# A change to a kernel

A Trainium2 kernel in raw Bass. Each change is traced through the code before it is run; then its result is given, and at the end why.

## The inputs

The reference program's inputs, by name, type and shape:

~~~text
L0_attn_x: float32 [8, 512, 128]
L0_attn_Wq: float32 [128, 128]
L0_attn_bq: float32 [128]
L0_attn_Wk: float32 [128, 128]
L0_attn_bk: float32 [128]
L0_attn_Wv: float32 [128, 128]
L0_attn_bv: float32 [128]
L0_attn_Wo: float32 [128, 128]
L0_attn_bo: float32 [128]
L0_ffn_Ws1: float32 [128, 512]
L0_ffn_bs1: float32 [512]
L0_ffn_Ws2: float32 [256, 128]
L0_ffn_bs2: float32 [128]
L0_ffn_We1: float32 [12, 128, 768]
L0_ffn_be1: float32 [12, 768]
L0_ffn_We2: float32 [12, 384, 128]
L0_ffn_be2: float32 [12, 128]
L0_ffn_Wr: float32 [128, 12]
L0_ffn_br: float32 [12]
L1_attn_ln1_g: float32 [128]
L1_attn_ln1_b: float32 [128]
L1_attn_Wq: float32 [128, 1024]
L1_attn_Wk: float32 [128, 1024]
L1_attn_Wv: float32 [128, 1024]
L1_attn_Wo: float32 [1024, 128]
L1_attn_ln2_g: float32 [128]
L1_attn_ln2_b: float32 [128]
L1_attn_Wf1: float32 [128, 512]
L1_attn_Wf2: float32 [512, 128]
L1_ffn_W_fc: float32 [512, 128]
L1_ffn_ln_w: float32 [512]
L1_ffn_ln_b: float32 [512]
L1_ffn_W_proj: float32 [128, 512]
L2_attn_keys: float32 [1, 512, 128]
L2_attn_values: float32 [1, 512, 128]
L2_attn_Wq_w: float32 [128, 128]
L2_attn_Wq_b: float32 [128]
L2_attn_Wk_w: float32 [128, 128]
L2_attn_Wk_b: float32 [128]
L2_attn_Wv_w: float32 [128, 128]
L2_attn_Wv_b: float32 [128]
L2_ffn_gate_w: float32 [12, 128]
L2_ffn_expert_bias: float32 [12]
L2_ffn_w1: float32 [8, 256, 128]
L2_ffn_w2: float32 [8, 128, 256]
L3_attn_w_qkv: float32 [128, 384]
L3_attn_b_qkv: float32 [384]
L3_attn_a_q: float32 [8, 16]
L3_attn_b_q: float32 [16, 8]
L3_attn_a_v: float32 [8, 16]
L3_attn_b_v: float32 [16, 8]
L3_attn_w_proj: float32 [128, 128]
L3_attn_b_proj: float32 [128]
L3_ffn_w_freq_real: float32 [128, 128]
L3_ffn_w_freq_imag: float32 [128, 128]
L3_ffn_bias: float32 [128]
~~~

## The kernel

This version passes the check below. Parts that the changes do not touch are left out, as marked.

~~~python
from contextlib import ExitStack
import concourse.bass as bass
import numpy as np
from concourse import mybir
F32 = mybir.dt.float32
BF16 = mybir.dt.bfloat16
U32 = mybir.dt.uint32
ALU = mybir.AluOpType
ACT = mybir.ActivationFunctionType
AX = mybir.AxisListType
P = 128
B = 8
T = 512
NT = T // P
H = 16
HD = P // H
GH = 4
NG = H // GH
LN_EPS = 1e-5
MASKED = -1e30
DECAY_ROWS = 4
PARTS = 3
MAX_ROW = 96
class Flag:
    def __init__(self, sem, per, lead=1, first=0):
        self.sem, self.per, self.lead, self.first = sem, per, lead, first
    def upto(self, turn, k):
        return turn * self.per + (self.lead * self.per + k)
    def wait(self, engine, turn, k=None):
        engine.wait_ge(self.sem, self.upto(turn, self.per if k is None else k))
class Chain:
    def __init__(self, signal, engine, turn):
        self.flag, self.engine, self.turn, self.n = signal, engine, turn, 0
# ... lines 34 to 37 left out
    def wait(self):
        self.flag.wait(self.engine, self.turn, self.n)
    def end(self):
        assert self.n == self.flag.per, (self.n, self.flag.per)
class Stage:
    def __init__(self, nc, ctx, tag):
        self.nc, self.ctx, self.tag, self.flags, self.sems = nc, ctx, tag, [], []
    def sb(self, name, shape, dt=F32):
        return self.ctx.enter_context(self.nc.sbuf_tensor(f"{self.tag}_{name}", shape, dt))
    def ps(self, name, shape):
        return self.ctx.enter_context(self.nc.psum_tensor(f"{self.tag}_{name}", shape, F32))
# ... lines 49 to 51 left out
    def flag(self, name, per, lead=1, first=0):
        s = Flag(self.sem(name), per, lead, first)
        self.flags.append(s)
        return s
    def credit(self):
        with self.nc.Block() as block:
            @block.sync
            def _(sp):
                for s in self.flags:
                    if s.lead + s.first:
                        sp.sem_inc(s.sem, (s.lead + s.first) * s.per)
# ... lines 63 to 69 left out
def stand(engine, passed):
    engine.sem_inc(passed, 1)
def turns(engine, n):
    return engine.Fori(0, n)
def batch(array, b):
    return array[:, bass.ds(b, 1), :, :].rearrange("p a t d -> p (a t) d")
class Load:
    def __init__(self, m, G, src, normalised=True, affine=None):
# ... lines 78 to 80 left out
        self.psX = m.ps("psX", [P, T])
# ... lines 82 to 85 left out
    def scalar(self, e, b):
        self.turned.wait(e, b - 1)
        self.x_kept.wait(e, b - 1)
        x = batch(self.src, b)
        if not self.normalised:
            e.activation(self.xs[:], x, ACT.Copy).then_inc(self.xs_ready.sem, 1)
            return
        for t in range(NT):
            last = e.activation(self.xs[:, t, :], x[:, t, :], ACT.Identity,
                                scale=self.G.rstd[:, bass.ds(b, 1), t], bias=self.G.shift[:, bass.ds(b, 1), t])
        last.then_inc(self.xs_ready.sem, 1)
    def pool(self, e, b):
        self.xs_ready.wait(e, b)
        e.tensor_copy(batch(self.src, b), self.xs[:]).then_inc(self.x_kept.sem, 1)
# ... lines 100 to 105 left out
    def vector(self, e, b, users):
        self.turned.wait(e, b)
        for s in users:
            s.wait(e, b - 1)
        out, turned = self.xT[:].rearrange("d (p t) -> d t p", t=NT), self.psX[:].rearrange("d (t p) -> d t p", t=NT)
        if self.affine is None:
            e.tensor_copy(out, turned).then_inc(self.xT_ready.sem, 1)
        else:
            gain, offset = self.affine
            e.tensor_scalar(out, turned, gain[:, 0:1], offset[:, 0:1], ALU.mult, ALU.add)\
             .then_inc(self.xT_ready.sem, 1)
# ... lines 117 to 126 left out
    def vector(self, e, b, row):
        self.summed.wait(e, b)
        stand(e, self.passed)
        for t in range(NT):
            last = e.bn_stats(self.stats[:, t, :], row[:, t, :])
        last.then_inc(self.stat.sem, 1)
        self.stat.wait(e, b)
        stand(e, self.passed)
        for t in range(NT):
            last = e.bn_aggr(self.mv[:, t, :], self.stats[:, t, :])
        last.then_inc(self.aggregated.sem, 1)
        self.aggregated.wait(e, b)
        e.tensor_copy(batch(self.G.mv, b), self.mv[:]).then_inc(self.mv_kept.sem, 1)
    def finish(self, e, sem):
        G = self.G
        self.mv_kept.wait(e, B - 1)
        rstd, shift = G.rstd[:, 0:B, :], G.shift[:, 0:B, :]
        e.tensor_scalar(rstd, G.mv[:, 0:B, :, 1], LN_EPS, None, ALU.add).then_inc(sem, 1)
        e.wait_ge(sem, 1)
        e.tensor_tensor(rstd, rstd, G.minus_half[:, 0:B, :], ALU.pow).then_inc(sem, 1)
        e.wait_ge(sem, 2)
        e.tensor_tensor(shift, G.mv[:, 0:B, :, 0], rstd, ALU.mult).then_inc(sem, 1)
        e.wait_ge(sem, 3)
        e.tensor_scalar(shift, shift, -1.0, None, ALU.mult).then_inc(sem, 1)
        e.wait_ge(sem, 4)
class Globals:
    pass
def setup(nc, ctx, a):
    G = Globals()
    m = Stage(nc, ctx, "g")
    G.X = m.sb("X", [P, B + 1, NT, P])
    G.X1 = m.sb("X1", [P, B + 1, NT, P])
    G.mv = m.sb("mv", [P, B + 1, NT, 2])
    G.rstd = m.sb("rstd", [P, B + 1, NT])
    G.shift = m.sb("shift", [P, B + 1, NT])
    G.minus_half = m.sb("minus_half", [P, B + 1, NT])
    G.ident = m.sb("ident", [P, P])
    G.identb = m.sb("identb", [P, P], BF16)
    loaded, filled = m.sem("loaded"), m.sem("filled")
    with nc.Block() as block:
        @block.sync
        def _(sp):
            sp.dma_start(G.ident[:], a["c_ident"]).then_inc(loaded, 16)
            sp.dma_start(G.X[:, 0:B, :, :], a["L0_attn_x"].rearrange("b (p t) d -> p b t d", t=NT)).then_inc(loaded, 16)
            sp.wait_ge(loaded, 32)
        @block.gpsimd
        def _(pool):
            pool.memset(G.rstd[:], 1.0)
            pool.memset(G.X[:, B, :, :], 0.0)
            pool.memset(G.X1[:, B, :, :], 0.0)
            pool.memset(G.mv[:, B, :, :], 0.0)
            pool.memset(G.shift[:], 0.0)
            pool.memset(G.minus_half[:], -0.5).then_inc(filled, 1)
        @block.vector
        def _(dve):
            dve.wait_ge(loaded, 32)
            dve.tensor_copy(G.identb[:], G.ident[:]).then_inc(filled, 1)
    return G
def project(nc, G, tag, src, n, q=None, k=None, v=None, normalised=True):
    with ExitStack() as ctx:
        m = Stage(nc, ctx, tag)
        load = Load(m, G, src, normalised)
        sides = [s for s in (q, k) if s]
        loaded, prepared = m.sem("loaded"), m.sem("prepared")
        nload = 0
        for i, s in enumerate(sides):
            s["W"] = m.sb(f"W{i}", [P, P])
            s["bias"] = m.sb(f"bias{i}", [P, 1])
            s["sbias"] = m.sb(f"sbias{i}", [P, 1])
# ... lines 196 to 202 stand in the diff
            s["mixed"] = m.flag(f"mixed{i}", 1)
            s["full_ready"] = m.flag(f"full_ready{i}", 1)
# ... lines 205 to 212 stand in the diff
            bvc = m.sb("bvc", [P, 1])
            psV = m.ps("psV", [P, NT, P])
            vraw = m.sb("vraw", [P, T]) if v["mix"] else None
            v_projected = m.flag("v_projected", 1)
            v_raw_ready = m.flag("v_raw_ready", 1)
            v_mixed = m.flag("v_mixed", 1)
            v_added = m.flag("v_added", 1)
            v_ready = m.flag("v_ready", 1)
# ... lines 221 to 226 stand in the diff
                for s in sides:
                    sp.dma_start(s["W"][:], s["w"]).then_inc(loaded, 16)
                    sp.dma_start(s["bias"][:], s["b"].rearrange("(p a) -> p a", a=1)).then_inc(loaded, 16)
                if v:
                    sp.dma_start(Wv[:], v["w"]).then_inc(loaded, 16)
# ... lines 232 to 254 stand in the diff
                        act.activation(vraw[:], psV[:].rearrange("p t d -> p (t d)"), ACT.Identity,
                                       bias=bvc[:, 0:1]).then_inc(v_raw_ready.sem, 1)
                    for s in sides:
                        if s["mix"] is not None:
                            s["projected"].wait(act, b)
                            s["mixed"].wait(act, b - 1)
                            act.activation(s["raw"][:], s["ps"][:], ACT.Identity,
                                           bias=s["bias"][:, 0:1]).then_inc(s["raw_ready"].sem, 1)
                            s["mixed"].wait(act, b)
                            kw = dict(scale=s["scale"])
                        else:
                            s["projected"].wait(act, b)
# ... lines 267 to 290 stand in the diff
                        pe.matmul(s["ps"][:], s["W"][:], xT[:], start=True, stop=True)\
                          .then_inc(s["projected"].sem, 1)
                    if v:
                        v_added.wait(pe, b - 1)
                        if v["mix"] is None:
                            for t in range(NT):
                                last = pe.matmul(psV[:, t, :], xT[:, t * P:(t + 1) * P], Wv[:],
                                                 start=True, stop=True)
                            last.then_inc(v_projected.sem, 1)
                        else:
                            pe.matmul(psV[:].rearrange("p t d -> p (t d)"), Wv[:], xT[:], start=True, stop=True)\
                              .then_inc(v_projected.sem, 1)
                            v_raw_ready.wait(pe, b)
                            for t in range(NT):
                                last = pe.matmul(psV[:, t, :], vraw[:, t * P:(t + 1) * P], v["mix"][:],
                                                 start=True, stop=True)
                            last.then_inc(v_mixed.sem, 1)
                    for s in sides:
                        if s["mix"] is not None:
                            s["raw_ready"].wait(pe, b)
# ... lines 311 to 316 stand in the diff
                for s in sides:
                    dve.tensor_scalar(s["sbias"][:], s["bias"][:], s["scale"], None, ALU.mult)\
                       .then_inc(prepared, 1)
# ... lines 320 to 326 stand in the diff
                        if v["mix"] is None:
                            dve.tensor_tensor(out, psV[:], bv[:].unsqueeze(1).broadcast_to([P, NT, P]), ALU.add)\
                               .then_inc(v_added.sem, 1)
                        else:
                            dve.tensor_copy(out, psV[:]).then_inc(v_added.sem, 1)
# ... lines 332 to 354 stand in the diff
        m = Stage(nc, ctx, tag)
        KC = 1 if shared_keys else 2
        QS = Stacked(m, "QS", 2).tiles
        KS = Stacked(m, "KS", KC).tiles
        VA = [m.sb(f"VA{i}", [P, NT, H, 32]) for i in range(KC)]
        PT = [m.sb(f"PT{i}", [P, GH, T]) for i in range(2)]
        negmax = [m.sb(f"negmax{i}", [P, GH, NT]) for i in range(2)]
        mrest = m.sb("mrest", [NT * GH, P])
        mparts = m.sb("mparts", [NT * GH, PARTS, P], BF16)
        Osb = m.sb("Osb", [P, T])
        rden = m.sb("rden", [P, NT, GH, 1])
        masks = m.sb("masks", [P, 2, P], BF16)
        psA = [m.ps(f"psA{i}", [P, T]) for i in range(3)]
        psB = [m.ps(f"psB{i}", [P, T]) for i in range(3)]
        psO = m.ps("psO", [P, T])
        psT = m.ps("psT", [P, T])
        queries_in = m.flag("queries_in", 16 * PARTS * PARTS)
        keys_in = m.flag("keys_in", 16 * PARTS * PARTS)
        values_in = m.flag("values_in", 1)
        row_scores = m.flag("row_scores", 16)
        maxed = m.flag("maxed", 16)
        max_turned = m.flag("max_turned", 1)
        max_split = m.flag("max_split", 4)
        max_in = m.flag("max_in", 16 * PARTS)
        col_scores = m.flag("col_scores", 16)
        exped = m.flag("exped", 16)
        weighted = m.flag("weighted", 4, lead=5)
        out_copied = m.flag("out_copied", 1, first=-1)
        out_turned = m.flag("out_turned", 1, lead=2, first=-1)
        out_scaled = m.flag("out_scaled", 2, lead=3, first=-1)
        constant = m.sem("constant")
        cleared = m.sem("cleared")
        m.credit()
        def tokens(t):
            return slice(t * P, (t + 1) * P)
        BANK = [0, 1, 2] * 4 + [0, 1, 0, 2]
        def before(n):
            return max(k for k in range(n - 16, n) if BANK[k % 16] == BANK[n])
        with nc.Block() as block:
            @block.gpsimd
            def _(pool):
                for tile in QS + KS:
                    pool.memset(tile[:], 0.0)
                pool.memset(O[:, B + 1, :, :], 0.0)
                for tile in VA:
                    last = pool.memset(tile[:], 0.0)
                last.then_inc(cleared, 1)
            @block.sync
            def _(sp):
                sp.wait_ge(cleared, 1)
                if causal:
                    for tile in QS:
                        sp.dma_start(tile[0:DECAY_ROWS, :, :], a["c_qdecay"]).then_inc(constant, 16)
                    for tile in KS:
                        sp.dma_start(tile[0:DECAY_ROWS, :, :], a["c_kdecay"]).then_inc(constant, 16)
# ... lines 410 to 412 left out
            def _(dve):
                dve.wait_ge(cleared, 1)
                for tile in KS:
                    dve.memset(tile[MAX_ROW:MAX_ROW + PARTS, :, :], 1.0)
                for tile in VA:
                    dve.memset(tile[:, :, :, HD:HD + 1], 1.0)
                dve.memset(psO[:], 1.0)
        def slots(body):
            def walk(engine):
                with engine.Fori(0, B - 2, 2) as b:
                    for i in range(2):
                        body(engine, b + i, i, False, False)
                for i in range(2):
                    body(engine, B - 2 + i, i, i == 1, i == 1)
            return walk
        with nc.Block() as block:
            @block.sync
            def _(sp):
                def load(b, i, first=False):
                    if not first:
                        col_scores.wait(sp, 4 * (b - 2) + 3)
                    for j in range(PARTS):
                        for row, src in stack_rows(qparts, b, True, j):
                            sp.dma_start(QS[i][row:row + HD, :, :], src).then_inc(queries_in.sem, 16)
                        if not shared_keys:
                            for row, src in stack_rows(kparts, b, False, j):
                                sp.dma_start(KS[i][row:row + HD, :, :], src).then_inc(keys_in.sem, 16)
                if shared_keys:
                    for j in range(PARTS):
                        for row, src in stack_rows(kparts, 0, False, j):
                            sp.dma_start(KS[0][row:row + HD, :, :], src).then_inc(keys_in.sem, 16)
                load(0, 0, True)
                def max_rows(b, i, g):
                    for j, steps in enumerate((1, 3, 4)):
                        max_split.wait(sp, 4 * b + g, steps)
                        dst = QS[i][MAX_ROW + j:MAX_ROW + j + 1, GH * g:GH * g + GH, :]
                        sp.dma_start(dst, mparts[:, j, :]).then_inc(max_in.sem, 16)
                def body(sp, b, i, last, _):
                    max_rows(b, i, 0)
                    if not last:
                        load(b + 1, (i + 1) % 2)
                    for g in range(1, NG):
                        max_rows(b, i, g)
                slots(body)(sp)
            @block.gpsimd
            def _(pool):
                if shared_keys:
                    src = Vc[:, 0, :, :].rearrange("p t (h d) -> p t h d", d=HD)
                    pool.tensor_copy(VA[0][:, :, :, 0:HD], src).then_inc(values_in.sem, 1)
                else:
                    def body(pool, b, i, last, _):
                        weighted.wait(pool, 4 * (b - 2) + 3)
                        src = Vc[:, bass.ds(b, 1), :, :].rearrange("p a t (h d) -> p (a t) h d", d=HD)
                        pool.tensor_copy(VA[i][:, :, :, 0:HD], src).then_inc(values_in.sem, 1)
                    slots(body)(pool)
            @block.tensor
            def _(pe):
# ... lines 470 to 535 left out
                def body(pe, b, i, last, _):
                    for g in range(NG):
                        G4 = 4 * b + g
                        ahead = not (last and g >= 2)
                        end = last and g == NG - 1
                        ai, ag = (i, g + 2) if g < 2 else ((i + 1) % 2, g - 2)
                        if g == 2 and ahead:
                            operands(b + 1)
                        if g == 0 and not shared_keys:
                            values_in.wait(pe, b)
                        for u in range(units):
                            if u == 2:
                                turn_out(G4 - 1, end)
                            if u < units - 1:
                                following = (G4, i, g, u + 1)
                            elif not end:
                                following = (G4 + 1, i if g < NG - 1 else (i + 1) % 2, (g + 1) % NG, 0)
                                max_in.wait(pe, G4 + 1)
                            else:
                                following = None
                            for hh in range(GH):
                                if following:
                                    columns(*following, hh)
                                if ahead:
                                    rows(G4 + 2, ai, ag, u, hh)
                                if u == 0 and hh == 1 and not end:
                                    turn_max(G4 + 1, (g + 1) % 2)
                                if hh == 1:
                                    weigh(G4, i, g, u)
                    if last:
                        turn_out(4 * b + 3, True)
                slots(body)(pe)
            @block.scalar
            def _(act):
# ... lines 570 to 573 left out
                def body(act, b, i, last, _):
                    for g in range(NG):
                        G4 = 4 * b + g
                        for u in range(units):
                            N = T - u * P if causal else T
                            weighted.wait(act, G4, u - 1)
                            for hh in range(GH):
                                n = GH * u + hh
                                col_scores.wait(act, G4, n + 1)
                                act.activation(PT[u % 2][:, hh, 0:N], psB[BANK[n]][:, 0:N], ACT.Exp)\
                                   .then_inc(exped.sem, 1)
                                if n == 2:
                                    copy_out(act, G4 - 1)
                    if last:
                        copy_out(act, 4 * b + 3)
                slots(body)(act)
            @block.vector
            def _(dve):
# ... lines 592 to 599 left out
                def split_max(G4, step):
# ... lines 601 to 605 left out
                    else:
                        max_split.wait(dve, G4, step)
                        if step == 1:
                            made = dve.tensor_tensor(mrest[:], rows16, mparts[:, 0, :], ALU.subtract)
                        elif step == 2:
                            made = dve.tensor_copy(mparts[:, 1, :], mrest[:])
                        else:
                            made = dve.tensor_tensor(mparts[:, 2, :], mrest[:], mparts[:, 1, :], ALU.subtract)
                    made.then_inc(max_split.sem, 1)
                def scale_out(b, g, G4, step):
                    turned = psT[:].rearrange("p (t h c) -> p t h c", t=NT, h=GH)
                    if step == 0:
                        out_turned.wait(dve, G4)
                        dve.reciprocal(rden[:], turned[:, :, :, HD:HD + 1]).then_inc(out_scaled.sem, 1)
                    else:
                        out_scaled.wait(dve, G4, 1)
                        dst = O[:, bass.ds(b + 1, 1), :, GH * HD * g:GH * HD * (g + 1)]\
                            .rearrange("p a t (h d) -> p (a t) h d", d=HD)
                        dve.tensor_tensor(dst, turned[:, :, :, 0:HD], rden[:].broadcast_to([P, NT, GH, HD]),
# ... lines 625 to 630 left out
                def body(dve, b, i, last, _):
                    for g in range(NG):
                        G4 = 4 * b + g
                        for n in range(units * GH):
                            if not (last and g >= 2):
                                maximum(G4 + 2, g % 2, n)
                            if 2 <= n < 6 and not (last and g == NG - 1):
                                split_max(G4 + 1, n - 2)
                            if n in (10, 12):
                                scale_out(b if g else b - 1, (g - 1) % NG, G4 - 1, (n - 10) // 2)
                    if last:
                        for step in range(2):
                            scale_out(b, 3, 4 * b + 3, step)
                slots(body)(dve)
def attention_output(nc, G, tag, a, O, w, bias):
    with ExitStack() as ctx:
# ... lines 647 to 651 left out
        psT = m.ps("psT", [P, T])
        psY = m.ps("psY", [P, NT, P])
# ... lines 654 to 663 left out
        with nc.Block() as block:
# ... lines 665 to 671 left out
            def _(pool):
                if w is not None:
                    pool.wait_ge(loaded, 32)
                with turns(pool, B) as b:
# ... lines 676 to 678 left out
                        pool.tensor_tensor(base[:], x, bo[:].unsqueeze(1).broadcast_to([P, NT, P]), ALU.add)\
                            .then_inc(base_ready.sem, 1)
                    else:
                        pool.tensor_tensor(base[:], x, x, ALU.add).then_inc(base_ready.sem, 1)
                post.finish(pool, finished)
            @block.scalar
            def _(act):
                def fetch(b):
                    turned.wait(act, b - 1)
                    act.activation(os_[:], batch(O, b + 1), ACT.Copy).then_inc(copied.sem, 1)
                fetch(0)
                with turns(act, B) as b:
                    fetch(b + 1)
                    if w is not None:
                        projected.wait(act, b - 1)
                        act.activation(oT[:], psT[:], ACT.Copy).then_inc(oT_ready.sem, 1)
            @block.tensor
            def _(pe):
                if w is not None:
                    pe.wait_ge(loaded, 32)
                def turn(b):
                    copied.wait(pe, b)
                    if w is not None:
                        oT_ready.wait(pe, b - 1)
                    else:
                        post.summed.wait(pe, b - 1)
                    for t in range(NT):
                        last = pe.transpose(psT[:, t * P:(t + 1) * P], os_[:, t, :], G.ident[:])
                    last.then_inc(turned.sem, 1)
                turn(0)
                with turns(pe, B) as b:
                    turn(b + 1)
                    if w is not None:
                        post.summed.wait(pe, b - 1)
                        for t in range(NT):
                            last = pe.matmul(psY[:, t, :], oT[:, t:T:NT], W[:], start=True, stop=True)
                        last.then_inc(projected.sem, 1)
            @block.vector
            def _(dve):
                with turns(dve, B) as b:
                    base_ready.wait(dve, b)
                    x = batch(G.X, b)
                    if w is not None:
                        projected.wait(dve, b)
                        dve.tensor_tensor(x, psY[:], base[:], ALU.add).then_inc(post.summed.sem, 1)
                    else:
                        turned.wait(dve, b)
                        dve.tensor_tensor(x, psT[:].rearrange("p (t c) -> p t c", t=NT), base[:], ALU.add)\
                           .then_inc(post.summed.sem, 1)
                    post.vector(dve, b, x)
def attention_stage(nc, G, tag, a, kind):
    scale = float(np.float32(1.0) / np.sqrt(np.float32(HD)))
    with ExitStack() as ctx:
        m = Stage(nc, ctx, tag)
# ... lines 733 to 740 stand in the diff
            v = dict(w=a["L0_attn_Wv"], b=a["L0_attn_bv"], relu=False, mix=None, out=Vc)
            project(nc, G, tag + "p", G.X, B, q, k, v)
            attend(nc, G, tag + "a", a, qparts, kparts, Vc, O, True, False)
            attention_output(nc, G, tag + "o", a, O, a["L0_attn_Wo"], a["L0_attn_bo"])
        elif kind == "cross":
            q = dict(w=a["L2_attn_Wq_w"], b=a["L2_attn_Wq_b"], scale=scale, func=ACT.Relu, mix=None, parts=qparts)
            k = dict(w=a["L2_attn_Wk_w"], b=a["L2_attn_Wk_b"], scale=1.0, func=ACT.Relu, mix=None, parts=kparts)
            v = dict(w=a["L2_attn_Wv_w"], b=a["L2_attn_Wv_b"], relu=True, mix=None, out=Vc)
            KV = m.sb("KV", [P, 3, NT, P])
            spare = m.sem("spare")
            kv_in = m.sem("kv_in")
            ctx.callback(m.retire)
            with nc.Block() as block:
                @block.sync
                def _(sp):
                    for i, name in enumerate(("L2_attn_keys", "L2_attn_values")):
                        sp.dma_start(KV[:, i, :, :], a[name].rearrange("a (p t) d -> p (a t) d", t=NT))\
                          .then_inc(kv_in, 16)
                    sp.wait_ge(kv_in, 32)
                @block.gpsimd
                def _(pool):
                    pool.memset(KV[:, 2, :, :], 0.0).then_inc(spare, 1)
            project(nc, G, tag + "k", KV[:, 0:2, :, :], 1, k=k, normalised=False)
            project(nc, G, tag + "v", KV[:, 1:3, :, :], 1, v=v, normalised=False)
            project(nc, G, tag + "p", G.X, B, q=q)
            attend(nc, G, tag + "a", a, qparts, kparts, Vc, O, False, True)
            attention_output(nc, G, tag + "o", a, O, None, None)
        else:
            mixes = lora(nc, G, m, a)
            ctx.callback(m.retire)
            q = dict(w=a["L3_wq"], b=a["L3_bq"], scale=scale, func=ACT.Identity, mix=mixes[0], parts=qparts)
            k = dict(w=a["L3_wk"], b=a["L3_bk"], scale=1.0, func=ACT.Identity, mix=None, parts=kparts)
            v = dict(w=a["L3_wv"], b=a["L3_bv"], relu=False, mix=mixes[1], out=Vc)
            project(nc, G, tag + "p", G.X, B, q, k, v)
            attend(nc, G, tag + "a", a, qparts, kparts, Vc, O, False, False)
            attention_output(nc, G, tag + "o", a, O, a["L3_attn_w_proj"], a["L3_attn_b_proj"])
def lora(nc, G, m, a):
    LORA_SCALE = 2.0
    R = 16
    A = [m.sb(f"A{i}", [R, P]) for i in range(2)]
    Bm = [m.sb(f"B{i}", [R, P]) for i in range(2)]
    blocks = m.sb("blocks", [P, P])
    out = [m.sb(f"mix{i}", [P, P]) for i in range(2)]
    loaded, made, masked, added = m.sem("l_in"), m.sem("l_mm"), m.sem("l_mask"), m.sem("l_add")
    with ExitStack() as ctx:
        ps = [ctx.enter_context(nc.psum_tensor(f"{m.tag}_psL{i}", [P, T], F32)) for i in range(2)]
        with nc.Block() as block:
            @block.sync
            def _(sp):
                sp.dma_start(blocks[:], a["c_blocks"]).then_inc(loaded, 16)
                for i, side in enumerate("qv"):
                    sp.dma_start(A[i][:].rearrange("r (h d) -> r h d", h=H),
                                 a[f"L3_a{side}T"].unsqueeze(1).broadcast_to([R, H, HD])).then_inc(loaded, 16)
                    sp.dma_start(Bm[i][:].rearrange("r (h d) -> r h d", h=H),
                                 a[f"L3_attn_b_{side}"].unsqueeze(1).broadcast_to([R, H, HD])).then_inc(loaded, 16)
                sp.wait_ge(loaded, 80)
            @block.tensor
            def _(pe):
                pe.wait_ge(loaded, 80)
                for i in range(2):
                    pe.matmul(ps[i][:, 0:P], A[i][:], Bm[i][:], start=True, stop=True).then_inc(made, 1)
            @block.vector
            def _(dve):
                dve.wait_ge(loaded, 80)
                for i in range(2):
                    dve.wait_ge(made, i + 1)
                    dve.scalar_tensor_tensor(out=out[i][:], in0=ps[i][:, 0:P], scalar=LORA_SCALE, in1=blocks[:],
# ... lines 808 to 811 left out
def expert_stage(nc, G, tag, a, gated):
# ... lines 813 to 822 left out
    with ExitStack() as ctx:
        m = Stage(nc, ctx, tag)
        load, post = Load(m, G, G.X), Post(m, G)
# ... lines 826 to 849 left out
        psa = [m.ps(f"psa{i}", [P, T]) for i in range(2)]
        psg = [m.ps(f"psg{i}", [P, T]) for i in range(2)]
        psY = [m.ps(f"psY{i}", [P, NT, P]) for i in range(2)]
        psR = m.ps("psR", [P, T])
# ... lines 854 to 870 left out
        with nc.Block() as block:
# ... lines 872 to 897 left out
            def _(act):
# ... lines 899 to 901 left out
                with turns(act, B) as b:
                    for n, (x, c) in enumerate(chunks):
# ... lines 904 to 910 left out
                        else:
                            yielded.wait(act, b, max(x - 1, 0))
                            ps = (psa + psg)[n % 4]
                            act.activation(act_[x % 2][:, c, :], ps[:], ACT.Silu).then_inc(activated.sem, 1)
# ... lines 915 to 921 left out
            def _(pool):
                pool.memset(w[:], 1.0).then_inc(ones, 1)
                load.pool(pool, 0)
                with turns(pool, B) as b:
# ... lines 926 to 928 left out
            def _(pe):
# ... lines 930 to 956 left out
                with turns(pe, B) as b:
# ... lines 958 to 979 left out
            def _(dve):
                dve.wait_ge(small_in, nsmall)
                dve.wait_ge(ones, 1)
                def rank(b):
# ... lines 984 to 998 left out
                    c.step(dve.tensor_tensor(margin[:], top[:, :, 0], top[:, :, 1], ALU.subtract))
# ... lines 1000 to 1002 left out
                def route(b):
# ... lines 1004 to 1008 left out
                    for i, half in enumerate((0.5, -0.5)):
                        dve.tensor_scalar(share[:, i, :], th[:, :, 0], half, 0.5, ALU.mult, ALU.add)
                    for i in range(2):
                        last = dve.tensor_tensor(hit[:, i, :, :], iota[:].unsqueeze(1).broadcast_to([P, NT, E]),
# ... lines 1013 to 1029 left out
                def add(b, x):
# ... lines 1031 to 1034 left out
                    for t in range(NT):
                        if e == E:
                            last = dve.tensor_copy(acc[:, t, :], psY[x % 2][:, t, :])
                        else:
                            last = dve.scalar_tensor_tensor(out=acc[:, t, :], in0=psY[x % 2][:, t, :],
# ... lines 1040 to 1043 left out
                with turns(dve, B) as b:
# ... lines 1045 to 1083 left out
def restat(nc, G, tag):
    with ExitStack() as ctx:
# ... lines 1086 to 1089 left out
        with nc.Block() as block:
            @block.scalar
            def _(act):
                act.preload_act_table(ACT.Identity)
                with turns(act, B) as b:
                    x = batch(G.X, b)
                    for t in range(NT):
                        last = act.activation(x[:, t, :], x[:, t, :], ACT.Identity,
                                              scale=G.rstd[:, bass.ds(b, 1), t], bias=G.shift[:, bass.ds(b, 1), t])
                    last.then_inc(post.summed.sem, 1)
            @block.vector
            def _(dve):
                with turns(dve, B) as b:
# ... lines 1103 to 1106 left out
def linear_attention_stage(nc, G, tag, a):
    restat(nc, G, tag + "s")
    DH, PAIRS, W_ = 64, 8, 65
    EPS_DEN = 1e-6
    with ExitStack() as ctx:
        m = Stage(nc, ctx, tag)
        gain, offset = m.sb("gain", [P, 1]), m.sb("offset", [P, 1])
        load, post = Load(m, G, G.X, affine=(gain, offset)), Post(m, G)
# ... lines 1115 to 1117 left out
        VA = m.sb("VA", [P, NT, H, W_])
# ... lines 1119 to 1128 left out
        psQ, psK = m.ps("psQ", [P, T]), m.ps("psK", [P, T])
        psA = [m.ps(f"psA{i}", [P, T]) for i in range(2)]
        psN = [m.ps(f"psN{i}", [P, T]) for i in range(2)]
        psM = m.ps("psM", [P, T])
# ... lines 1133 to 1150 left out
        with nc.Block() as block:
# ... lines 1152 to 1163 left out
            def _(pool):
# ... lines 1165 to 1168 left out
                with turns(pool, B) as b:
# ... lines 1170 to 1173 left out
            def _(pe):
# ... lines 1175 to 1205 left out
                def numerators(b, r, half):
                    if half == 0:
                        masked.wait(pe, b, 2 * r + 2)
                    state_copied.wait(pe, b, 3 * r + (1 if half == 0 else 3))
                    n = 2 * r + half
                    divided.wait(pe, b, 3 * (n - 1))
                    for i in range(2):
                        c = 2 * half + i
                        for h in range(2):
                            out = psN[half][:, (2 * i + h) * W_:(2 * i + h + 1) * W_]
# ... lines 1216 to 1221 left out
                with turns(pe, B) as b:
# ... lines 1223 to 1264 left out
            def _(act):
                act.preload_act_table(ACT.Exp)
                act.wait_ge(cleared, 1)
                with turns(act, B) as b:
# ... lines 1269 to 1279 left out
                    def features(r):
                        for i, ps in enumerate((psQ, psK)):
                            qk_made.wait(act, b, 2 * r + i + 1)
                            phi.wait(act, b, 3 * r - (1 if i == 0 else 0))
                            act.activation(ex[i][:], ps[:], ACT.Exp).then_inc(qk_exped.sem, 1)
                            act.activation(re[i][:], ps[:], ACT.Relu).then_inc(qk_exped.sem, 1)
# ... lines 1286 to 1307 left out
            def _(dve):
                dve.wait_ge(loaded, 112)
                dve.wait_ge(cleared, 1)
                with turns(dve, B) as b:
# ... lines 1312 to 1332 left out
                    def divide(r, half):
                        n = 2 * r + half
# ... lines 1335 to 1337 left out
                        ps = psN[half][:, 0:4 * W_].rearrange("p (q w) -> p q w", w=W_)
                        dve.tensor_scalar(den[half][:], ps[:, :, DH:W_], EPS_DEN, None, ALU.max)\
                           .then_inc(divided.sem, 1)
                        divided.wait(dve, b, 3 * n + 1)
                        dve.reciprocal(den[half][:], den[half][:]).then_inc(divided.sem, 1)
                        divided.wait(dve, b, 3 * n + 2)
                        dst = o[:, 2 * half:2 * half + 2, r * P:(r + 1) * P].rearrange("p c (h d) -> p c h d", h=2)
                        num = psN[half][:, 0:4 * W_].rearrange("p (c h w) -> p c h w", c=2, h=2)
                        d4 = den[half][:].rearrange("p (c h) a -> p c h a", c=2)
                        dve.tensor_tensor(dst, num[:, :, :, 0:DH], d4.broadcast_to([P, 2, 2, DH]), ALU.mult)\
# ... lines 1348 to 1362 left out
def gelu_stage(nc, G, tag, a):
    C = 4
    with ExitStack() as ctx:
        m = Stage(nc, ctx, tag)
        gain, offset = m.sb("gain", [P, 1]), m.sb("offset", [P, 1])
        load, post = Load(m, G, G.X1, affine=(gain, offset)), Post(m, G)
# ... lines 1369 to 1371 left out
        psH = [m.ps(f"psH{i}", [P, T]) for i in range(2)]
        psY = m.ps("psY", [P, NT, P])
# ... lines 1374 to 1379 left out
        with nc.Block() as block:
# ... lines 1381 to 1389 left out
            def _(act):
                act.preload_act_table(ACT.Gelu)
                load.scalar(act, 0)
                with turns(act, B) as b:
# ... lines 1394 to 1399 left out
            def _(pool):
                pool.sem_inc(load.x_kept.sem, 1)
                with turns(pool, B) as b:
# ... lines 1403 to 1408 left out
            def _(pe):
                pe.wait_ge(loaded, 64)
                load.tensor(pe, 0)
                with turns(pe, B) as b:
# ... lines 1413 to 1426 left out
            def _(dve):
                dve.wait_ge(loaded, 64)
                load.vector(dve, 0, [hidden])
                with turns(dve, B) as b:
# ... lines 1431 to 1436 left out
def ternary_stage(nc, G, tag, a):
    C, F = 4, 512
    with ExitStack() as ctx:
        m = Stage(nc, ctx, tag)
        load, post = Load(m, G, G.X), Post(m, G)
        Wfc, Wp = m.sb("Wfc", [P, F]), m.sb("Wp", [P, F])
        above, below = m.sb("above", [P, F]), m.sb("below", [P, F])
        size, half = m.sb("size", [P, 2]), m.sb("half", [P, 2, 2])
# ... lines 1445 to 1450 left out
        psH = [m.ps(f"psH{i}", [P, F]) for i in range(2)]
        psT = [m.ps(f"psT{i}", [P, T]) for i in range(2)]
        psY = m.ps("psY", [P, NT, P])
# ... lines 1454 to 1465 left out
        with nc.Block() as block:
# ... lines 1467 to 1475 left out
            def _(dve):
# ... lines 1477 to 1482 left out
                dve.tensor_scalar(half[:, 0, :], psY[:, 0, 0:2], 1.0 / (P * F), 1e-6, ALU.mult, ALU.add)\
                   .then_inc(prep, 1)
                dve.wait_ge(prep, 1)
                dve.tensor_scalar(half[:, 1, :], half[:, 0, :], -0.5, None, ALU.mult).then_inc(prep, 1)
                dve.wait_ge(prep, 2)
                dve.tensor_scalar(half[:, 0, :], half[:, 0, :], 0.5, None, ALU.mult).then_inc(prep, 1)
                dve.wait_ge(prep, 3)
                for i, w in enumerate((Wfc, Wp)):
                    dve.wait_ge(prep, 3 + 3 * i)
                    dve.tensor_scalar(above[:], w[:], half[:, 0, i:i + 1], None, ALU.is_gt).then_inc(prep, 1)
                    dve.tensor_scalar(below[:], w[:], half[:, 1, i:i + 1], None, ALU.is_lt).then_inc(prep, 1)
                    dve.wait_ge(prep, 5 + 3 * i)
                    dve.tensor_tensor(w[:], above[:], below[:], ALU.subtract).then_inc(prep, 1)
# ... lines 1496 to 1499 left out
        with nc.Block() as block:
            @block.scalar
            def _(act):
                act.preload_act_table(ACT.Gelu)
                load.scalar(act, 0)
                with turns(act, B) as b:
# ... lines 1506 to 1515 left out
            def _(pool):
                load.pool(pool, 0)
                with turns(pool, B) as b:
# ... lines 1519 to 1534 left out
            def _(pe):
                load.tensor(pe, 0)
                with turns(pe, B) as b:
# ... lines 1538 to 1558 left out
            def _(dve):
                load.vector(dve, 0, [hidden])
                with turns(dve, B) as b:
# ... lines 1562 to 1582 left out
def fourier_stage(nc, G, tag, a):
    with ExitStack() as ctx:
        m = Stage(nc, ctx, tag)
        load, post = Load(m, G, G.X), Post(m, G)
# ... lines 1587 to 1591 left out
        psM = m.ps("psM", [P, 3, P])
        psY = m.ps("psY", [P, NT, P])
# ... lines 1594 to 1597 left out
        with nc.Block() as block:
            @block.sync
            def _(sp):
                for dst, n in ((Wr, "L3_ffn_w_freq_real"), (Wi, "L3_ffn_w_freq_imag"), (Cc, "c_cos"), (Ss, "c_sin")):
                    sp.dma_start(dst[:], a[n]).then_inc(loaded, 16)
# ... lines 1603 to 1627 left out
        with nc.Block() as block:
            @block.scalar
            def _(act):
                act.preload_act_table(ACT.Identity)
                load.scalar(act, 0)
                with turns(act, B) as b:
                    load.scalar(act, b + 1)
            @block.gpsimd
            def _(pool):
                with turns(pool, B) as b:
# ... lines 1638 to 1645 left out
            def _(pe):
                load.tensor(pe, 0)
                with turns(pe, B) as b:
# ... lines 1649 to 1655 left out
            def _(dve):
                load.vector(dve, 0, [projected])
                with turns(dve, B) as b:
# ... lines 1659 to 1664 left out
def constants():
    i = np.arange(P)
    t = np.arange(T)
    bf = np.dtype("bfloat16") if False else mybir.dt.np(BF16)
# ... lines 1669 to 1672 left out
    rep = lambda x: np.ascontiguousarray(np.broadcast_to(x[:, None, :], (4, H, T))).astype(bf)
    future = np.where(i[None, :] > i[:, None], MASKED, 0.0)
    masks = np.stack([future, future.T], axis=1).astype(bf)
    angle = 2 * np.pi * ((i[:, None] * i[None, :]) % P) / P
    return {
# ... lines 1678 to 1681 left out
        "c_blocks": (i[:, None] // HD == i[None, :] // HD).astype(np.float32),
# ... lines 1683 to 1728 left out
def store(nc, G, out):
    with ExitStack() as ctx:
        m = Stage(nc, ctx, "st")
        y = m.sb("y", [P, B, NT, P])
        ready, stored = m.sem("ready"), m.sem("stored")
        with nc.Block() as block:
            @block.scalar
            def _(act):
                act.preload_act_table(ACT.Identity)
                with turns(act, B) as b:
                    for t in range(NT):
                        last = act.activation(batch(y, b)[:, t, :], batch(G.X, b)[:, t, :], ACT.Identity,
                                              scale=G.rstd[:, bass.ds(b, 1), t], bias=G.shift[:, bass.ds(b, 1), t])
                    last.then_inc(ready, 1)
            @block.sync
            def _(sp):
                dst = out.rearrange("b (p t) d -> b p t d", t=NT)
                with turns(sp, B) as b:
                    sp.wait_ge(ready, b + 1)
                    sp.dma_start(dst[bass.ds(b, 1), :, :, :].rearrange("a p t d -> p (a t) d"), batch(y, b))\
                      .then_inc(stored, 16)
                sp.wait_ge(stored, 16 * B)
def kernel(**inputs):
# ... lines 1752 to 1755 left out
    a = {n: nc.dram_tensor(n, v.shape, mybir.dt.from_np(v.dtype), kind="ExternalInput").ap()
         for n, v in arrays.items()}
    out = nc.dram_tensor("out", (B, T, P), F32, kind="ExternalOutput").ap()
    program(nc, a, out)
    return run_bass_kernel_spmd(nc, [arrays], core_ids=[0]).results[0]["out"]
~~~

## The check

Each version is built for the chip and then run in the instruction-level simulator with its race detector on. The run must end, and the outputs must be finite and agree with the reference within bounds. A version can fail by a data race, a semaphore race, a deadlock, NaN or inf, wrong values, a read of memory that it has not written, or a refusal by the build. The simulator fills memory that was never written with NaN and refuses most reads of bytes that still belong to an earlier tile.

## Change 1, to the kernel above

~~~diff
--- before.py
+++ after.py
@@ -196,7 +196,7 @@
             s["full"] = m.sb(f"full{i}", [P, T])
             s["raw"] = m.sb(f"raw{i}", [P, T]) if s["mix"] else None
             s["rest"] = m.sb(f"rest{i}", [P, T])
-            s["bf"] = m.sb(f"bf{i}", [P, PARTS, T], BF16)
+            s["bf"] = [m.sb(f"bf{i}{c}", [P, PARTS, T], BF16) for c in range(2)]
             s["ps"] = m.ps(f"ps{i}", [P, T])
             s["projected"] = m.flag(f"projected{i}", 1)
             s["raw_ready"] = m.flag(f"raw_ready{i}", 1)
@@ -205,8 +205,8 @@
             s["high_ready"] = m.flag(f"high_ready{i}", 1)
             s["rest_ready"] = m.flag(f"rest_ready{i}", 1)
             s["mid_ready"] = m.flag(f"mid_ready{i}", 1)
-            s["low_ready"] = m.flag(f"low_ready{i}", 1)
-            s["stored"] = m.flag(f"stored{i}", 16 * PARTS)
+            s["low_ready"] = m.flag(f"low_ready{i}", 1, lead=2)
+            s["stored"] = [m.flag(f"stored{i}{c}", 16) for c in range(2)]
         if v:
             Wv = m.sb("Wv", [P, P])
             bv = m.sb("bv", [P, P])
@@ -221,6 +221,13 @@
         m.credit()
         xT, xT_users = load.xT, [s["projected"] for s in sides] + ([v_projected] if v else [])
         nload = 32 * len(sides) + (48 if v else 0)
+        def batches(engine, body):
+            if n == 1:
+                body(engine, 0, 0, 0)
+                return
+            with engine.Fori(0, n // 2) as half:
+                for i in range(2):
+                    body(engine, 2 * half + i, i, half)
         with nc.Block() as block:
             @block.sync
             def _(sp):
@@ -232,23 +239,23 @@
                     row = v["b"].rearrange("(a n) -> a n", a=1)
                     sp.dma_start(bv[:], row.broadcast_to([P, P])).then_inc(loaded, 16)
                     sp.dma_start(bvc[:], v["b"].rearrange("(p a) -> p a", a=1)).then_inc(loaded, 16)
-                with turns(sp, n) as b:
+                def body(sp, b, i, half):
                     for s in sides:
-                        s["high_ready"].wait(sp, b)
-                        s["mid_ready"].wait(sp, b)
                         s["low_ready"].wait(sp, b)
-                        for j in range(PARTS):
-                            dst = s["parts"][bass.ds(b, 1), j, :, :, :].rearrange("a d h n -> h (a d) n")
-                            sp.dma_start(dst, s["bf"][:, j, :]).then_inc(s["stored"].sem, 16)
+                        dst = s["parts"][bass.ds(b, 1), :, :, :, :].rearrange("a h d j n -> (a h d) j n")
+                        sp.dma_start(dst, s["bf"][i][:]).then_inc(s["stored"][i].sem, 16)
+                batches(sp, body)
                 for s in sides:
-                    s["stored"].wait(sp, n - 1)
+                    for i in range(min(n, 2)):
+                        s["stored"][i].wait(sp, (n - 1) // 2)
             @block.scalar
             def _(act):
                 act.preload_act_table(ACT.Identity)
                 act.wait_ge(loaded, nload)
                 act.wait_ge(prepared, max(len(sides), 1))
                 load.scalar(act, 0)
-                with turns(act, n) as b:
+                def body(act, b, i, half):
+                    load.scalar(act, b + 1)
                     if v and v["mix"] is not None:
                         v_projected.wait(act, b)
                         v_mixed.wait(act, b - 1)
@@ -267,24 +274,26 @@
                             kw = dict(scale=s["scale"], bias=s["sbias"][:, 0:1])
                         s["rest_ready"].wait(act, b - 1)
                         act.activation(s["full"][:], s["ps"][:], s["func"], **kw).then_inc(s["full_ready"].sem, 1)
-                        s["stored"].wait(act, b - 1)
-                        act.activation(s["bf"][:, 0, :], s["ps"][:], s["func"], **kw).then_inc(s["high_ready"].sem, 1)
-                    load.scalar(act, b + 1)
+                        s["stored"][i].wait(act, half - 1)
+                        act.activation(s["bf"][i][:, 0, :], s["ps"][:], s["func"], **kw)\
+                           .then_inc(s["high_ready"].sem, 1)
+                batches(act, body)
             @block.gpsimd
             def _(pool):
                 load.pool(pool, 0)
-                with turns(pool, n) as b:
+                def body(pool, b, i, half):
+                    load.pool(pool, b + 1)
                     for s in sides:
                         s["mid_ready"].wait(pool, b)
-                        s["stored"].wait(pool, b - 1)
-                        pool.tensor_tensor(s["bf"][:, 2, :], s["rest"][:], s["bf"][:, 1, :],
+                        s["stored"][i].wait(pool, half - 1)
+                        pool.tensor_tensor(s["bf"][i][:, 2, :], s["rest"][:], s["bf"][i][:, 1, :],
                                            ALU.subtract).then_inc(s["low_ready"].sem, 1)
-                    load.pool(pool, b + 1)
+                batches(pool, body)
             @block.tensor
             def _(pe):
                 pe.wait_ge(loaded, nload)
                 load.tensor(pe, 0)
-                with turns(pe, n) as b:
+                def body(pe, b, i, half):
                     load.xT_ready.wait(pe, b)
                     for s in sides:
                         s["high_ready"].wait(pe, b - 1)
@@ -311,6 +320,7 @@
                             pe.matmul(s["ps"][:], s["mix"][:], s["raw"][:], start=True, stop=True)\
                               .then_inc(s["mixed"].sem, 1)
                     load.tensor(pe, b + 1)
+                batches(pe, body)
             @block.vector
             def _(dve):
                 dve.wait_ge(loaded, nload)
@@ -320,7 +330,7 @@
                 if not sides:
                     dve.sem_inc(prepared, 1)
                 load.vector(dve, 0, xT_users)
-                with turns(dve, n) as b:
+                def body(dve, b, i, half):
                     if v:
                         (v_projected if v["mix"] is None else v_mixed).wait(dve, b)
                         out = batch(v["out"], b)
@@ -332,23 +342,24 @@
                         if v["relu"]:
                             v_added.wait(dve, b)
                             dve.tensor_scalar(out, out, 0.0, None, ALU.max).then_inc(v_ready.sem, 1)
+                    load.vector(dve, b + 1, xT_users)
                     for s in sides:
                         s["full_ready"].wait(dve, b)
                         s["high_ready"].wait(dve, b)
                         s["low_ready"].wait(dve, b - 1)
-                        dve.tensor_tensor(s["rest"][:], s["full"][:], s["bf"][:, 0, :], ALU.subtract)\
+                        dve.tensor_tensor(s["rest"][:], s["full"][:], s["bf"][i][:, 0, :], ALU.subtract)\
                            .then_inc(s["rest_ready"].sem, 1)
                         s["rest_ready"].wait(dve, b)
-                        s["stored"].wait(dve, b - 1)
-                        dve.tensor_copy(s["bf"][:, 1, :], s["rest"][:]).then_inc(s["mid_ready"].sem, 1)
-                    load.vector(dve, b + 1, xT_users)
+                        s["stored"][i].wait(dve, half - 1)
+                        dve.tensor_copy(s["bf"][i][:, 1, :], s["rest"][:]).then_inc(s["mid_ready"].sem, 1)
+                batches(dve, body)
 class Stacked:
     def __init__(self, m, name, copies):
         self.tiles = [m.sb(f"{name}{i}", [P, H, T], BF16) for i in range(copies)]
 def stack_rows(parts, b, query, j):
     if query:
-        return [(DECAY_ROWS + 24 * j + HD * i, parts[b, j, :, :, :]) for i in range(PARTS)]
-    return [(DECAY_ROWS + 24 * j + HD * i, parts[b, i, :, :, :]) for i in range(PARTS)]
+        return [(DECAY_ROWS + 24 * j + HD * i, parts[b, :, :, j, :].rearrange("h d n -> d h n")) for i in range(PARTS)]
+    return [(DECAY_ROWS + 24 * j + HD * i, parts[b, :, :, i, :].rearrange("h d n -> d h n")) for i in range(PARTS)]
 def attend(nc, G, tag, a, qparts, kparts, Vc, O, causal, shared_keys):
     units = NT
     with ExitStack() as ctx:
@@ -733,8 +744,8 @@
         one = kind == "cross"
         O = m.sb("O", [P, B + 2, NT, P])
         Vc = m.sb("Vc", [P, 1 if one else B, NT, P])
-        qparts = nc.dram_tensor(f"{tag}_qparts", [B, PARTS, HD, H, T], BF16, kind="Internal").ap()
-        kparts = nc.dram_tensor(f"{tag}_kparts", [1 if one else B, PARTS, HD, H, T], BF16, kind="Internal").ap()
+        qparts = nc.dram_tensor(f"{tag}_qparts", [B, H, HD, PARTS, T], BF16, kind="Internal").ap()
+        kparts = nc.dram_tensor(f"{tag}_kparts", [1 if one else B, H, HD, PARTS, T], BF16, kind="Internal").ap()
         if kind == "decay":
             q = dict(w=a["L0_attn_Wq"], b=a["L0_attn_bq"], scale=scale, func=ACT.Identity, mix=None, parts=qparts)
             k = dict(w=a["L0_attn_Wk"], b=a["L0_attn_bk"], scale=1.0, func=ACT.Identity, mix=None, parts=kparts)
~~~

### Trace

1. The diff by hunk.
- `s["bf"]` becomes two tiles `bf{i}0`, `bf{i}1`, each [128, 3, 512] bf16.
- `low_ready` takes `lead=2`; `stored` becomes two flags of 16 each.
- New `batches`: runs the body once statically for n == 1, else `Fori(0, n // 2)` with i in 0, 1 and b = 2*half + i.
- SP: the `high_ready` and `mid_ready` waits go; one DMA of a whole `bf[i]` replaces three; the final wait covers `stored[0..1]`.
- ACT: `load.scalar(act, b + 1)` moves to the body's head; writes of `bf[i][:, 0, :]` wait `stored[i]` at `half - 1`.
- Pool: `load.pool(b + 1)` moves to the head; `bf[i][:, 2, :]` likewise.
- PE: loop form only.
- DVE: `load.vector(b + 1)` moves between the v part and the sides; `bf[i]` indices.
- `stack_rows` and both DRAM tensors: layout [B, H, HD, PARTS, T].

2. Flag arithmetic. `upto` gives turn*per + lead*per + k, and `credit` adds (lead + first)*per. For `stored[i]` (16, lead 1), credit is 16. `s["stored"][i].wait(act, half - 1)` asks 16 at half 0, 32 at half 1, 64 at half 3. One DMA adds 16 per trip, so 32 means the store of trip 0 landed. The last wait, turn (8-1)//2 = 3, asks 3*16+32 = 80 = 16 + 4*16. For n = 1 it asks 32 = 16 + 16 on `stored[0]` alone, through `range(min(n, 2))`. All counts are reached exactly.

3. `low_ready` with lead 2: credit 2. SP at b asks b+3, met by the pool's (b+1)th increment. DVE's `low_ready.wait(dve, b - 1)` asks b+2: 2 at b = 0, 9 at b = 7, which is seven pool increments. The extra lead shifts credit and target alike, so it releases no wait early.

4. Can SP read `bf[i]` before parts 0 and 1 are written, with two waits removed? Pool increments `low_ready` after `s["mid_ready"].wait(pool, b)`. DVE increments `mid_ready` after `s["rest_ready"].wait(dve, b)`, and the rest subtract came after `s["high_ready"].wait(dve, b)`. Each increment sits on the producing instruction, so `low_ready` at b carries ACT's part 0, DVE's part 1 and Pool's part 2.

5. Reuse of `bf[i]` at b = 2 against b = 0. ACT, DVE and Pool each wait `stored[i]` at half - 1 = 0, value 32, before their write. The DMA's full 16 means its data landed, as the Trainium skill's DMA page states for a full increment. DVE's read of part 0 and Pool's read of part 1 at b = 0 precede `low_ready`, hence the store. Can two DMAs share one semaphore in flight? The store at b = 2 needs Pool's low at b = 2, which needs the first store complete. At most one is in flight per semaphore, so that page's warning about two DMAs sharing a count does not apply.

6. The single tiles `rest`, `full`, `ps`. DVE overwrites `rest` at b after low at b-1, which follows Pool's read and, through `mid_ready`, DVE's own copy. ACT overwrites `full` after `rest_ready` at b-1. PE overwrites `ps` after `high_ready` at b-1, whose increment is on the last of the ACT reads in a strict FIFO engine. Double buffering lets no engine skip these.

7. Does ACT's moved `load.scalar(b + 1)` deadlock? It waits `turned` at b and `x_kept` at b. At b = 0 both come from prologues: PE's `load.tensor(pe, 0)` and Pool's `load.pool(pool, 0)`, each fed by ACT's own prologue `load.scalar(act, 0)`. At b = 3, `turned(3)` is the tail of PE body 2, and `x_kept(3)` is the head of Pool body 2, which follows Pool body 1 and so `mid_ready(1)`. PE body 2 needs ACT's raw results of body 2, already issued; its `high_ready` wait is for body 1. No dependence reaches ACT body 3.

8. Does DVE's moved `load.vector(b + 1)` deadlock? It waits `turned(b+1)` at the tail of PE body b, plus `projected(b)` and `v_projected(b)`. PE body b needs `high_ready(b-1)`, `v_added(b-1)`, `v_raw_ready(b)` and the q `raw_ready(b)`. In ACT body b the v raw and q raw come before any full activation; those fulls wait `rest_ready(b-1)`, from DVE body b-1, already passed. The stored waits concern b-2. For n = 8, b = 7, the tail produces `turned(8)` from the spare batch. `v_added(b)` precedes the moved call in DVE order. The inside of `load.tensor` is left out; any wait on psX's reader can only concern `xT_ready(b)`, issued by the previous `load.vector`. The question closes without a cycle.

9. `xT` is overwritten only after all listed users at b, including the v matmuls; the mix matmuls read `raw` and `vraw`, not `xT`. `xs` is rewritten after `turned` and `x_kept`, so the earlier issue is still guarded. Pool's write back to `src` batch b+1 waits `xs_ready(b+1)`, after ACT's read.

10. n = 1 calls: `body(engine, 0, 0, 0)`. ACT loads batch 1: of `KV[:, 0:2]` the values, of `KV[:, 1:3]` the zeroed spare. Pool copies unnormalised data back unchanged. `bass.ds(0, 1)` fits `kparts` of first size 1. In the v-only call the side loops are empty.

11. Layout. Destination `"a h d j n -> (a h d) j n"` is [128, 3, 512], with partition h*8+d; the old `h (a d) n` gave the same partition. Reading `parts[b, :, :, j, :]` as `d h n` gives [8, 16, 512] for `QS[i][row:row + HD, :, :]`, as before; queries take j and keys take i, unchanged. Nine DMAs still match `16 * PARTS * PARTS`. Each SBUF side takes partitions from dim 0, and runs are contiguous.

12. Space grows by 3072 bytes per partition per side, 6144 in all, beside G.X and X1 (18432 each), O (20480) and Vc (16384): far from the limit. The new flags add one semaphore per side. `2 * half + i` has the form of `4 * b + g` and `b + i`, already used for registers.

13. Forecast: no fault is found. The riskiest new access is ACT's write of `bf[i][:, 0, :]` while an older store may still read it; `s["stored"][i].wait(act, half - 1)` closes it. The residual risk lies in the left-out lines of `Load.tensor` and in the builder's view of the new DMA pattern.

Verdict before the run: it passes the check (chance of passing: 90 in 100).

### Result

The version passed the check.

## Why change 1 passed

A near version failed with a semaphore race:

~~~text
SemaphoreRace: SP (I-157) increments semaphore 116:A0p_stored0 from 48 to 64 and is not ordered after Activation (I-256)'s wait for it >= 48, which can be met by SP (I-145) (incremented it to 48) and also by this update: on hardware the wait may pass after either.
~~~

From that version to this one (the hunks that bear on the fault; 3 others are left out):

~~~diff
--- before.py
+++ after.py
@@ -207,5 +207,5 @@
             s["mid_ready"] = m.flag(f"mid_ready{i}", 1)
             s["low_ready"] = m.flag(f"low_ready{i}", 1, lead=2)
-            s["stored"] = m.flag(f"stored{i}", 16, lead=2)
+            s["stored"] = [m.flag(f"stored{i}{c}", 16) for c in range(2)]
         if v:
             Wv = m.sb("Wv", [P, P])
@@ -224,9 +224,9 @@
         def batches(engine, body):
             if n == 1:
-                body(engine, 0, 0)
+                body(engine, 0, 0, 0)
                 return
-            with engine.Fori(0, n - 1, 2) as b:
+            with engine.Fori(0, n // 2) as half:
                 for i in range(2):
-                    body(engine, b + i, i)
+                    body(engine, 2 * half + i, i, half)
         with nc.Block() as block:
             @block.sync
@@ -240,12 +240,13 @@
                     sp.dma_start(bv[:], row.broadcast_to([P, P])).then_inc(loaded, 16)
                     sp.dma_start(bvc[:], v["b"].rearrange("(p a) -> p a", a=1)).then_inc(loaded, 16)
-                def body(sp, b, i):
+                def body(sp, b, i, half):
                     for s in sides:
                         s["low_ready"].wait(sp, b)
                         dst = s["parts"][bass.ds(b, 1), :, :, :, :].rearrange("a h d j n -> (a h d) j n")
-                        sp.dma_start(dst, s["bf"][i][:]).then_inc(s["stored"].sem, 16)
+                        sp.dma_start(dst, s["bf"][i][:]).then_inc(s["stored"][i].sem, 16)
                 batches(sp, body)
                 for s in sides:
-                    s["stored"].wait(sp, n - 1)
+                    for i in range(min(n, 2)):
+                        s["stored"][i].wait(sp, (n - 1) // 2)
             @block.scalar
             def _(act):
@@ -274,5 +275,5 @@
                         s["rest_ready"].wait(act, b - 1)
                         act.activation(s["full"][:], s["ps"][:], s["func"], **kw).then_inc(s["full_ready"].sem, 1)
-                        s["stored"].wait(act, b - 2)
+                        s["stored"][i].wait(act, half - 1)
                         act.activation(s["bf"][i][:, 0, :], s["ps"][:], s["func"], **kw)\
                            .then_inc(s["high_ready"].sem, 1)
@@ -281,9 +282,9 @@
             def _(pool):
                 load.pool(pool, 0)
-                def body(pool, b, i):
+                def body(pool, b, i, half):
                     load.pool(pool, b + 1)
                     for s in sides:
                         s["mid_ready"].wait(pool, b)
-                        s["stored"].wait(pool, b - 2)
+                        s["stored"][i].wait(pool, half - 1)
                         pool.tensor_tensor(s["bf"][i][:, 2, :], s["rest"][:], s["bf"][i][:, 1, :],
                                            ALU.subtract).then_inc(s["low_ready"].sem, 1)
@@ -350,5 +351,5 @@
                            .then_inc(s["rest_ready"].sem, 1)
                         s["rest_ready"].wait(dve, b)
-                        s["stored"].wait(dve, b - 2)
+                        s["stored"][i].wait(dve, half - 1)
                         dve.tensor_copy(s["bf"][i][:, 1, :], s["rest"][:]).then_inc(s["mid_ready"].sem, 1)
                 batches(dve, body)
~~~

The easiest place to break was the reuse of `bf[i]` two batches later, guarded by a count that DMAs increment.

The near version had one `stored` flag with `lead=2`. ACT's `s["stored"].wait(act, b - 2)` at b = 2 asks 0*16 + 2*16 + 16 = 48, over a credit of 32. The store of batch 0 (likely I-145) raises it to 48, and that of batch 1 (likely I-157) to 64. With two tiles, the second store does not depend on that ACT wait or on the first store's completion, so both can be in flight on one semaphore. The message states the deciding rule: the wait "may pass after either". The Trainium skill's DMA page agrees, since a DMA's engines finish independently and another DMA's completions can fill the count.

Now `s["stored"] = [m.flag(f"stored{i}{c}", 16) for c in range(2)]` gives each tile its own semaphore. After the store of batch 0, the next increment of `stored[0]` is the store of batch 2. SP issues it after `s["low_ready"].wait(sp, b)`. That follows Pool's write, which follows `mid_ready` from DVE, which follows `high_ready` from ACT. ACT, DVE and Pool each wait `stored[i]` at `half - 1` before writing, so all three waits precede the increment. At half = 1 they ask 32, which is the credit of 16 plus one store.

The trace in hindsight. The forecast was right. Step 5 decided it: "At most one is in flight per semaphore", because the store of batch 2 needs low of batch 2, which needs the first store complete. Step 4 supplies the chain through `low_ready` on which that rests. The counts recompute: 32 at half 1, 64 at half 3, and 80 at the end.



Step 8 rested on the left-out lines of `load.tensor` ("can only concern `xT_ready(b)`"). Step 13 left open those lines and the builder's view of the new DMA pattern. The pass settles both for build and simulator; a run on a chip is not run.

To carry over. When a buffer stored by DMA is doubled and a wait asks for the count of one store rather than the total of all stores in flight on that semaphore, check that each semaphore has at most one store in flight: the next store on it must come after every wait for the previous one or after the previous one has completed, which one semaphore per copy gives here.
